# A change to a kernel

A Trainium2 kernel in raw Bass for eight cores. Each change is traced through the code before it is run; then its result is given, and at the end why.

## The kernel

This version passes the check below. Parts that the changes do not touch are left out, as marked.

~~~python
from contextlib import ExitStack
import concourse.bass as bass
from concourse import mybir
F32 = mybir.dt.float32
F32R = mybir.dt.float32r
ALU = mybir.AluOpType
ACT = mybir.ActivationFunctionType
CORES = 8
P = 128
EPS = 1e-5
DMA = 16
TAPS = 4
NS = 16
PACK = {}
_at = 0
for _name, _n in (("g1", 1), ("b1", 1), ("g2", 1), ("b2", 1), ("conv_b", 2),
                  ("dt_b", 2), ("D", 2), ("conv_w", 8), ("ffn_b1", 4), ("A_log", 32)):
    PACK[_name] = (_at, _at + _n)
    _at += _n
PACKED = _at
PE_AT = {"spread_c 2": -2.5, "sum_quad 0": 0.25, "spread_c 3": 1.6667, "spread_c 4": 1.8333, "spread_c 5": 3.25,
         "spread_c 6": 4.25, "spread_c 7": 6.25, "sum_quad 1": 6.75, "sum_quad 2": 10.25, "sum_quad 3": 10.75,
         "out_proj": 11.25, "turn_h": 12.75, "ffn1 0": 13.1, "ffn1 1": 13.2, "ffn2 0": 13.3, "ffn1 2": 13.4,
         "ffn2 1": 13.6, "ffn1 3": 13.7, "ffn2 2": 13.8, "ffn2 3": 13.9, "turn_x": 15.25, "turn_y": 23.25}
DVE_AT = {"scan 0": -10.5, "scan 1": -9.5, "read 0": -8.6667, "read 1": -8.3333, "scan 2": -7.6667,
          "read 2": -7.3333, "scan 3": -6.5, "read 3": -5.75, "scan 4": -5.25, "scan 5": -4.25,
          "scan 6": -3.6667, "read 4": -3.3333, "read 5": -2.6667, "scan 7": -2.3333, "add_quad 0": -0.75,
          "scan 8": -0.5, "scan 9": -0.25, "scan 10": 0.5, "read 6": 1.3333, "read 7": 1.6667, "read 8": 2.2,
          "scan 11": 2.4, "read 9": 2.6, "read 10": 2.8, "scan 12": 3.5, "read 11": 4.3333, "add_quad 1": 4.6667,
          "read 12": 5.5, "scan 13": 6.2, "scan 14": 6.4, "read 13": 6.6, "add_quad 2": 6.8, "read 14": 7.5,
          "scan 15": 8.25, "read 15": 8.5, "add_quad 3": 8.75, "gate": 9.5, "norm2": 10.5, "norm2_end": 11.5,
          "norm3": 13.5, "norm3_end": 14.3333, "split_x": 14.6667, "norm4": 25.5, "norm4_end": 28.5}
ACT_AT = {"split_hi 5": 1.5, "split_down 0": 8.3333, "split_hi 6": 8.6667, "split_down 1": 10.3333,
          "split_down 2": 10.6667, "turned_h": 11.2, "split_hi 7": 11.4, "relu 0": 11.6, "split_down 3": 11.8,
          "relu 1": 12.3333, "relu 2": 12.6667, "relu 3": 13.5, "high_x": 15.5, "split_down 4": 16.5,
          "take_sum": 17.5, "split_down 5": 20.5, "split_down 6": 21.5, "split_down 7": 24.5}
POOL_AT = {"split_lo 2": 1.5, "rsqrt 1 0": 7.25, "split_lo 3": 7.5, "split_lo 4": 7.75, "second 0": 11.3333,
           "rsqrt 2 0": 11.6667, "first 0": 12.25, "split_lo 5": 12.5, "first 1": 12.75, "first 2": 13.25,
           "second 1": 13.5, "second 2": 13.75, "first 3": 14.5, "split_lo 6": 15.0714, "split_down 0": 15.1429,
           "residuals": 15.2143, "rsqrt 1 1": 15.2857, "split_lo 7": 15.3571, "split_down 1": 15.4286,
           "split_down 2": 15.5, "split_down 3": 15.5714, "rsqrt 2 1": 15.6429, "split_down 4": 15.7143,
           "split_down 5": 15.7857, "split_down 6": 15.8571, "split_down 7": 15.9286}
DECAYS = [list(range(16)), [0, 1, 7, 2, 8, 9, 3, 10, 4, 11, 12, 5, 13, 6, 14, 15]]
def placed(table, start, end):
    for key in sorted((k for k, at in table.items() if start <= at < end), key=table.get):
        name, *numbers = key.split()
        yield name, [int(n) for n in numbers]
def build(nc, x, packed, conv_rows, win, xproj, rank_w, wout, w1, w2, ffn_b2, wg, wu, wd, bc_dram, out):
    NCH, L, DM = x.shape
    NE, _, FF = wg.shape
    NJ = L // P
    DI = win.shape[1] // 2
    NT = DI // P
    WIDE = NT * L
    FT = FF // P
    PAIRS = NE * FT // 2
    FFT = w1.shape[1] // P
    BC = 2 * NS
    XP = xproj.shape[1]
    RANK = rank_w.shape[0]
    LO = 64
    STAGE_RING, B_RING, B_SPREAD = 3, 4, 3
    LATE, DA_RING = range(7, NS), NS - 7
    NQ = NS // 2
    NR = NS // 4
    TOTAL = NCH * NS
    SPLITS = range(PAIRS - 2, NCH * PAIRS - 2)
    assert DM == P and NT == 2 and NCH == 2 and NJ == 2 and WIDE == 512
    with ExitStack() as ctx:
        def sb(name, shape, dt=F32):
            return ctx.enter_context(nc.sbuf_tensor(name, shape, dt))
        def bank(name):
            return ctx.enter_context(nc.psum_tensor(name, [P, 512], F32))
        def sem(name):
            return ctx.enter_context(nc.semaphore(name))
# ... lines 76 to 90 left out
        ident = sb("ident", [P, P])
# ... lines 92 to 101 left out
        xc = sb("xc", [P, NCH, WIDE])
        sz = sb("sz", [P, NCH, WIDE])
# ... lines 104 to 107 left out
        with ExitStack() as scans_only:
            dA = scans_only.enter_context(nc.sbuf_tensor("dA", [P, DA_RING, NT, L], F32))
            state = scans_only.enter_context(nc.sbuf_tensor("state", [P, NS, WIDE], F32))
# ... lines 111 to 118 left out
        y2 = win_sb
        x1 = sb("x1", [P, L])
        xs = dt[:, :, 0:L]
        hT = sb("hT", [P, L])
        fh = wconv
        x_hi = sb("x_hi", [P, NCH, L], F32R)
# ... lines 125 to 133 left out
        ps_g = [bank("ps_g0"), bank("ps_g1")]
        ps_u = [bank("ps_u0"), bank("ps_u1")]
        ps_m = bank("ps_m")
        ps_b = bank("ps_b")
        ps_c = bank("ps_c")
        ps_y = bank("ps_y")
# ... lines 140 to 142 left out
        def decay_bank(c, n):
            return ps_dA[n % DA0_RING] if c == 0 else (ps_u[1], ps_g[1])[n] if n < 2 else ps_y
# ... lines 145 to 163 left out
        turned = [sem(f"turned{k}") for k in range(4)]
        xnT_ready, conv_done, z_done, xc_ready, sz_ready = (
            sem("xnT_ready"), sem("conv_done"), sem("z_done"), sem("xc_ready"), sem("sz_ready"))
        z_copied, y_zeroed = sem("z_copied"), sem("y_zeroed")
        xproj_done, bc_ready, dt_done = sem("xproj_done"), sem("bc_ready"), sem("dt_done")
        bc_hi = [sem(f"bc_hi{c}") for c in range(NCH)]
        dt_ready, u_ready = sem("dt_ready"), sem("u_ready")
        b_spread, b_copied, c_spread = sem("b_spread"), sem("b_copied"), sem("c_spread")
        bc_rows = [sem(f"bc_rows{c}") for c in range(NCH)]
        w_first, dA_ready, w_ready, scanned, read_out, y_summed, dx_added, first_added, second_added, quad_added = (
            sem("w_first"), sem("dA_ready"), sem("w_ready"), sem("scanned"), sem("read_out"), sem("y_summed"), sem("dx_added"),
            sem("first_added"), [sem("second_added_pool"), sem("second_added_dve")], sem("quad_added"))
        y2_ready, out_done, x1_ready, xs_ready, hT_ready, xs1_ready = (
            sem("y2_ready"), sem("out_done"), sem("x1_ready"), sem("xs_ready"), sem("hT_ready"), sem("xs1_ready"))
        ffn1_done, fh_ready, ffn2_done, x2_ready = sem("ffn1_done"), sem("fh_ready"), sem("ffn2_done"), sem("x2_ready")
        x_hi_ready, x_lo_ready = sem("x_hi_ready"), sem("x_lo_ready")
# ... lines 180 to 182 left out
        yT_ready, res_ready = sem("yT_ready"), sem("res_ready")
        def col(name, k=0):
            return par[:, PACK[name][0] + k:PACK[name][0] + k + 1]
        def tile(t):
            return slice(t * L, (t + 1) * L)
        def blk(j):
            return slice(j * P, (j + 1) * P)
        def split_turn(e):
            return (e - SPLITS.start // 2) % NE
        def loads_of(q):
            return len([k for k in range(B_SPREAD, q + 1) if k != NQ and k % B_RING == q % B_RING])
        def since(eng, s, value):
            if value > 0:
                eng.wait_ge(s, value)
        def twice(a):
            return a.unsqueeze(1).to_broadcast([P, NT, L])
        def both(a):
            return a.rearrange("p (t l) -> p t l", t=NT)
# ... lines 201 to 211 left out
            def load_down(e):
                sp.dma_start(w_down[:, e, :].rearrange("p (k d) -> p k d", d=DM),
                             wd[e, :, :].rearrange("(k p) d -> p k d", p=P)).then_inc(wd_loaded[e], DMA)
            def store_bc(c):
                sp.wait_ge(bc_rows[c], 1)
                sp.dma_start(bc_dram[c, :, :], bc_raw[0:BC, :]).then_inc(bc_stored, DMA)
                sp.wait_ge(bc_stored, DMA * (c + 1))
# ... lines 219 to 224 left out
            def store(c):
                sp.wait_ge(res_ready, c + 1)
                sp.dma_start(out[c, :, :].rearrange("(j p) d -> p j d", p=P), res[:, c, :, :]).then_inc(stored, DMA)
            def load_x(c):
                sp.dma_start(xf[:, c, :, :], x[c, :, :].rearrange("(j p) d -> p j d", p=P)).then_inc(x_loaded[c], DMA)
# ... lines 230 to 263 left out
        def _(pe):
            mm = nc.tensor.matmul
            def turn(k, c, dst, src):
                for j in range(NJ):
                    last = nc.tensor.transpose(dst[:, blk(j)], src[:, blk(j)], ident[:, :])
                last.then_inc(turned[k], 1)
            def wake(times, dst):
                pe.wait_ge(zeroed, 1)
                for _ in range(times):
                    mm(dst[:, 0:256], idle[:, 0:P], idle[:, :], start=True, stop=True)
            def turn1(c):
                pe.wait_ge(ln_done[0], c + 1)
                pe.wait_ge(ident_made, 1)
                turn(0, c, ps_g[c], xn[:, c, :, :].rearrange("p j d -> p (j d)"))
            def x_in(t):
                if t == 0:
                    pe.wait_ge(xnT_ready, 1)
                    pe.wait_ge(win_loaded, DMA)
                mm(ps_u[t][:, 0:L], win_sb[:, blk(t)], xnT[:, 0, TAPS - 1:], start=True, stop=True).then_inc(xi_done, 1)
# ... lines 283 to 308 left out
            def fold_dt():
                pe.wait_ge(rank_loaded, DMA)
                for t in range(NT):
                    last = mm(ps_m[:, tile(t)], rank_sb[:, blk(t)], rank_sb[:, DI:2 * DI], start=True, stop=True)
                last.then_inc(wdt_done, 1)
# ... lines 314 to 328 left out
            def spread(dst, c, n0, s):
                for i in range(2):
                    last = mm(dst[:, tile(i)], pick_r[:, n0 + i:n0 + i + 1].to_broadcast([XP, P]), bc[:, c, :],
                              start=True, stop=True)
                last.then_inc(s, 1)
            def spread_b(c, q):
                pe.wait_ge(bc_ready, c + 1)
                if c:
                    pe.wait_ge(dt_ready, NT * NCH)
                elif q == 0:
                    pe.wait_ge(sz_ready, 1)
                elif q == 1:
                    pe.wait_ge(dt_ready, NT)
                spread((ps_b, ps_y, ps_m)[q] if c == 0 else ps_m, c, 2 * q, b_spread)
            def spread_c(c, q):
                g = c * NQ + q
                pe.wait_ge(bc_ready, c + 1)
                if g == 0:
                    pe.wait_ge(dt_ready, NT)
                if g == 1:
                    pe.wait_ge(b_copied, 1)
                since(pe, read_out, 2 * (g - 1))
                spread(ps_cs[q % 2], c, NS + 2 * q, c_spread)
            def sum_y(q):
# ... lines 353 to 357 left out
                for n in (2 * q, 2 * q + 1):
                    pe.wait_ge(read_out, n + 1)
                    mm(ps_y[:, :], ident[:, :], state[:, n, :], start=False, stop=n == NS - 1).then_inc(y_summed, 1)
            def sum_quad(r):
                if r == 0:
                    pe.wait_ge(scanned, NS + LATE.start)
                pe.wait_ge(quad_added, r + 1)
                mm(ps_y[:, :], ident[:, :], state[:, 4 * r, :], start=(r == 0), stop=(r == NR - 1)).then_inc(y_summed, 1)
            def add_in(a, dst):
                for j in range(NJ):
                    mm(dst[:, blk(j)], ident[:, :], a[:, j, :], start=(j == 0), stop=False)
            def out_proj(c, dst):
                if c == 0:
                    pe.wait_ge(scanned, NS)
                    add_in(xf[:, c, :, :], dst)
                pe.wait_ge(y2_ready, c + 1)
                pe.wait_ge(tailw_loaded, 3 * DMA)
                for j in range(NJ):
                    for t in range(NT):
                        last = mm(dst[:, blk(j)], y2[:, t * L + j * P:t * L + (j + 1) * P], wout_sb[:, t, :],
                                  start=(c == 1 and j == 0 and t == 0), stop=(j == NJ - 1 and t == NT - 1))
                last.then_inc(out_done, 1)
            def turn23(k, c, dst):
                pe.wait_ge(ln_done[k], c + 1)
                turn(k, c, dst, xn[:, c, :, :].rearrange("p j d -> p (j d)"))
            def ffn1(c, f, dst):
                if f == 0:
                    pe.wait_ge(hT_ready, c + 1)
                if f == 0 and c == 0:
                    pe.wait_ge(scanned, NS + 2)
                mm(dst[:, 0:L], w1_sb[:, blk(f)], hT[:, :], start=True, stop=True).then_inc(ffn1_done, 1)
            def ffn2(c, f, dst):
                pe.wait_ge(fh_ready, FFT * c + f + 1)
# ... lines 391 to 449 left out
            def add_turned(dst):
                pe.wait_ge(yT_ready, NCH)
                for j in range(NJ):
                    mm(dst[:, blk(j)], yT[:, blk(j)], ident[:, :], start=False, stop=False)
            def turn4(c, dst):
                pe.wait_ge(yT_ready, c + 1)
                turn(3, c, dst, yT)
            def beside(start, end):
                for name, (i, *_) in ((name, numbers or [0]) for name, numbers in placed(PE_AT, start, end)):
                    if name == "sum_quad":
                        sum_quad(i)
                    if name == "spread_c":
                        spread_c(1, i)
                    if name == "out_proj":
                        out_proj(1, ps_b)
                    if name == "turn_h":
                        turn23(1, 1, ps_c)
                    if name == "ffn1":
                        ffn1(1, i, (ps_y, ps_b)[i % 2])
                    if name == "ffn2":
                        ffn2(1, i, ps_c)
                    if name == "turn_x":
                        turn23(2, 1, ps_y)
                    if name == "turn_y":
                        turn4(0, ps_b)
# ... lines 475 to 541 left out
        def _(act):
            fn = nc.scalar.activation
            def evac1(c):
                act.wait_ge(turned[0], c + 1)
                act.wait_ge(par_loaded, DMA)
                fn(xnT[:, c, TAPS - 1:], ps_g[c][:, 0:L], ACT.Identity, scale=col("g1"), bias=col("b1")).then_inc(xnT_ready, 1)
# ... lines 548 to 555 left out
            def first_tap():
                act.wait_ge(xi_done, NT)
                fn(sg[:, 0, tile(1)], ps_u[1][:, 0:L], ACT.Copy, scale=col("conv_w", 2 * TAPS - 1)).then_inc(tap_made, 1)
            def copy_z():
                act.wait_ge(z_done, NCH)
                fn(sz[:, 1, :], ps_m[:, :], ACT.Copy).then_inc(z_copied, 1)
            def silu_z(c):
                if c:
                    act.wait_ge(z_copied, 1)
                else:
                    act.wait_ge(z_done, 1)
                fn(sz[:, c, :], sz[:, c, :] if c else ps_b[:, :], ACT.Silu).then_inc(sz_ready, 1)
            def softplus(c):
                nc.scalar.preload_act_table_set("softplus")
                for t in range(NT):
                    act.wait_ge(dt_done, t + 1 if c == 0 else 2 * NT)
                    src = (ps_y, ps_c)[t][:, 0:L] if c == 0 else ps_m[:, tile(t)]
                    fn(dt[:, c, tile(t)], src, ACT.Softplus, bias=col("dt_b", t)).then_inc(dt_ready, 1)
                nc.scalar.preload_act_table_set("exp_and_others")
            def exps(c, n):
                act.wait_ge(dt_ready, NT * (c + 1))
                if n == 0 and c == 0:
                    act.wait_ge(a_made, 1)
                    act.wait_ge(ps_zeroed, DA0_RING - 1)
                if n == DA0_RING - 1 and c == 0:
                    act.wait_ge(ps_zeroed, DA0_RING)
                if c and n == LATE.start:
                    act.wait_ge(zeroed, 3)
                if c == 0:
                    since(act, scanned, n - DA0_RING + 1)
                elif n < 2:
                    act.wait_ge(scanned, NS - 1 + n)
                elif n == 2:
                    act.wait_ge(y_zeroed, 1)
                elif n not in LATE:
                    act.wait_ge(scanned, NS + n)
                for t in range(NT):
                    dst = dA[:, n - LATE.start, t, 1:L] if c and n in LATE else decay_bank(c, n)[:, t * L + 1:(t + 1) * L]
                    last = fn(dst, dt[:, c, t * L + 1:(t + 1) * L], ACT.Exp, scale=a_neg[:, t, n:n + 1])
                last.then_inc(dA_ready, 1)
            def copy_b(c, q):
                if c == 0 and q == 0:
                    act.wait_ge(w_first, 1)
                    fn(b_rep[:, 0, L:2 * L], ps_b[:, L:2 * L], ACT.Copy).then_inc(b_copied, 1)
                else:
                    act.wait_ge(b_spread, c * B_SPREAD + q + 1)
                    if c:
                        act.wait_ge(w_ready, 2 * (NQ - B_RING) + 1)
                    fn(b_rep[:, q, :], (ps_m if c else (ps_b, ps_y, ps_m)[q])[:, :], ACT.Copy).then_inc(b_copied, 1)
            def high_bc():
                act.wait_ge(xproj_done, NCH)
                fn(bc[:, 1, :], ps_m[0:XP, 0:L], ACT.Copy).then_inc(bc_hi[1], 1)
            def rows_bc():
                act.wait_ge(bc_ready, NCH)
                act.wait_ge(bc_stored, DMA)
                fn(bc_raw[0:BC, :], ps_m[0:BC, 0:L], ACT.Copy).then_inc(bc_rows[1], 1)
            def take_wdt():
                act.wait_ge(wdt_done, 1)
                fn(wdt[:, :, :].rearrange("p t n -> p (t n)"), ps_m[:, :], ACT.Copy).then_inc(wdt_ready, 1)
            def diag(t):
                act.wait_ge(ident_made, 1)
                fn(diag_d[:, t, :], ident[:, :], ACT.Copy, scale=col("D", t)).then_inc(diag_made, 1)
            def evac2(c, src):
                act.wait_ge(turned[1], c + 1)
                fn(hT[:, :], src[:, 0:L], ACT.Identity, scale=col("g2"), bias=col("b2")).then_inc(hT_ready, 1)
            def relu(c, f, src):
                act.wait_ge(ffn1_done, FFT * c + f + 1)
                since(act, ffn2_done, c)
                fn(fh[:, f, :], src[:, 0:L], ACT.Relu, bias=col("ffn_b1", f)).then_inc(fh_ready, 1)
            def split_x(c, src):
                act.wait_ge(turned[2], c + 1)
                fn(x_hi[:, c, :], src[:, 0:L], ACT.Copy).then_inc(x_hi_ready, 1)
            def split_hi(e):
                act.wait_ge(stage_loaded[e % STAGE_RING], 2 * DMA * (e // STAGE_RING + 1))
                fn(w_hi[:, e, :, :], w_stage[:, e % STAGE_RING, :, :], ACT.Copy).then_inc(w_hi_made[e], 1)
            def split_down(k):
                e = (SPLITS.start // 2 + k) % NE
                act.wait_ge(scanned, TOTAL)
                act.wait_ge(wd_loaded[e], DMA)
                fn(wd_hi[:, e, :], w_down[:, e, :], ACT.Copy).then_inc(wd_hi_made, 1)
            def silu(c, p):
                g = c * PAIRS + p
                act.wait_ge(gates_full, g + 1)
                since(act, hm_ready, g - 1)
                fn(sg[:, p % 2, :], ps_g[p % 2][:, :], ACT.Silu).then_inc(silu_ready, 1)
            def hm_high(g):
                act.wait_ge(hm_ready, g + 1)
                if g == SPLITS.start:
                    act.wait_ge(y_summed, NS + NR)
                if g - 2 in SPLITS:
                    act.wait_ge(down_done, g - 1)
                    act.wait_ge(hm_lo_ready, g - 1 - SPLITS.start)
                fn(hm_hi[:, g % 2, :], hm[:, g % 2, :], ACT.Copy).then_inc(hm_hi_ready, 1)
            def take_sum(c):
                act.wait_ge(down_done, (PAIRS, SPLITS.stop)[c])
                since(act, turned[3], c)
                fn(yT[:, :], ps_m[:, 0:L], ACT.Copy).then_inc(yT_ready, 1)
            act.dma_start(par[:, :], packed).then_inc(par_loaded, DMA)
            act.dma_start(rank_sb[:, :], rank_w).then_inc(rank_loaded, DMA)
            act.dma_start(b2_rows[:, :], ffn_b2).then_inc(b2_loaded, DMA)
            nc.scalar.preload_act_table_set("exp_and_others")
# ... lines 657 to 689 left out
                if n == 12:
                    copy_b(1, 0)
            copy_z()
            for n in DECAYS[1]:
                exps(1, n)
                if n in (1, LATE.start):
                    split_hi({1: 3, LATE.start: 4}[n])
            nc.scalar.preload_act_table_set("silu_and_others")
            silu_z(1)
            for g in range(NCH * PAIRS):
                c, p = divmod(g, PAIRS)
                silu(c, p)
                if g - 1 in SPLITS:
# ... lines 703 to 718 left out
        def _(dve):
# ... lines 720 to 730 left out
            def ln_norm(k, c, dst, src):
                dve.wait_ge(ln_rstd[k], c + 1)
                for j in range(NJ):
                    last = ts(dst[:, j, :], src[:, blk(j)], mv[:, k, c, j, 0:1], rstd[:, k, c, j:j + 1],
                              ALU.subtract, ALU.mult)
                return last
            def flat(c):
                return xf[:, c, :, :].rearrange("p j d -> p (j d)")
            def norm1(c):
                dve.wait_ge(x_loaded[c], DMA)
                ln_stats(0, c, flat(c))
            def evac1(c):
                dve.wait_ge(turned[0], c + 1)
                dve.wait_ge(par_loaded, DMA)
                ts(xnT[:, c, TAPS - 1:], ps_g[c][:, 0:L], col("g1"), col("b1"), ALU.mult, ALU.add).then_inc(xnT_ready, 1)
            def norm1_end(c):
                ln_norm(0, c, xn[:, c, :, :], flat(c)).then_inc(ln_done[0], 1)
# ... lines 748 to 767 left out
            def low_bc():
                dve.wait_ge(bc_hi[1], 1)
                tt(bc[LO:XP, 1, :], ps_m[LO:XP, 0:L], bc[LO:XP, 1, :].bitcast(F32), ALU.subtract).then_inc(bc_ready, 1)
            def split_bc():
                dve.wait_ge(xproj_done, 1)
                nc.vector.tensor_copy(bc_raw[:, :], ps_m[0:XP, 0:L]).then_inc(bc_rows[0], 1)
                dve.wait_ge(bc_rows[0], 1)
                nc.vector.tensor_copy(bc[:, 0, :], bc_raw[:, :]).then_inc(bc_hi[0], 1)
                dve.wait_ge(bc_hi[0], 1)
                tt(bc[LO:XP, 0, :], ps_m[LO:XP, 0:L], bc[LO:XP, 0, :].bitcast(F32), ALU.subtract).then_inc(bc_ready, 1)
            def dbx():
                dve.wait_ge(u_ready, 1)
                dve.wait_ge(b_spread, 1)
                tt(both(state[:, 0, :]), both(u[:, 0, :]), twice(ps_b[:, 0:L]), ALU.mult).then_inc(w_first, 1)
            def scan(c, n):
                g = c * NS + n
                dve.wait_ge(dA_ready, c * NS + DECAYS[c].index(n) + 1)
                dve.wait_ge(*((w_ready, g) if g else (w_first, 1)))
                decay = dA[:, n - LATE.start, :, :].rearrange("p t l -> p (t l)") if c and n in LATE else decay_bank(c, n)[:, :]
                nc.vector.tensor_tensor_scan(state[:, n, :], decay, state[:, n, :], 0.0, ALU.mult, ALU.add).then_inc(scanned, 1)
            def read(c, n):
                g = c * NS + n
                dve.wait_ge(scanned, g + 1)
                q = n // 2
                dve.wait_ge(c_spread, c * NQ + q + 1)
                tt(both(state[:, n, :]), both(state[:, n, :]), twice(ps_cs[q % 2][:, tile(n % 2)]), ALU.mult).then_inc(read_out, 1)
            def reads(c, q):
                read(c, 2 * q)
                read(c, 2 * q + 1)
            def add_quad(r):
                dve.wait_ge(first_added, r + 1)
                if r == NR - 1:
                    dve.wait_ge(read_out, TOTAL)
                    tt(state[:, 4 * r + 2, :], state[:, 4 * r + 2, :], state[:, 4 * r + 3, :], ALU.add).then_inc(second_added[1], 1)
                    dve.wait_ge(second_added[1], 1)
                else:
                    dve.wait_ge(second_added[0], r + 1)
                tt(state[:, 4 * r, :], state[:, 4 * r, :], state[:, 4 * r + 2, :], ALU.add).then_inc(quad_added, 1)
            def gate(c):
                dve.wait_ge(y_summed, NS + c * NR)
                dve.wait_ge(sz_ready, c + 1)
                dve.wait_ge(z_copied, 1)
                since(dve, out_done, c)
                if c:
                    for t in range(NT):
                        stt(y2[:, tile(t)], xc[:, c, tile(t)], col("D", t), ps_y[:, tile(t)], ALU.mult, ALU.add).then_inc(dx_added, 1)
                    dve.wait_ge(dx_added, NT)
                tt(y2[:, :], y2[:, :] if c else ps_y[:, :], sz[:, c, :], ALU.mult).then_inc(y2_ready, 1)
            def norm2(c, src):
                dve.wait_ge(out_done, c + 1)
                if c:
                    tt(x1[:, :], flat(c), src[:, 0:L], ALU.add).then_inc(x1_ready, 1)
                    dve.wait_ge(x1_ready, 1)
                    src = x1
                ln_stats(1, c, src)
            def norm2_end(c, src):
                dve.wait_ge(turned[0], c + 1)
                ln_norm(1, c, xn[:, c, :, :], src).then_inc(ln_done[1], 1)
            def residuals(src):
                dve.wait_ge(xb_ready, 1)
                tt(xs[:, 0, :], xb[:, 0, :, :].rearrange("p j d -> p (j d)"), src[:, 0:L], ALU.add).then_inc(xs_ready, 1)
            def norm3(c, src):
                dve.wait_ge(ffn2_done, c + 1)
                if c:
                    dve.wait_ge(xs1_ready, 1)
                    tt(x1[:, :], xs[:, c, :], src[:, 0:L], ALU.add).then_inc(x2_ready, 1)
                    dve.wait_ge(x2_ready, 1)
                    src = x1
                ln_stats(2, c, src)
            def norm3_end(c, src):
                dve.wait_ge(turned[1], c + 1)
                ln_norm(2, c, xn[:, c, :, :], src).then_inc(ln_done[2], 1)
            def evac2(c, src):
                dve.wait_ge(turned[1], c + 1)
                ts(hT[:, :], src[:, 0:L], col("g2"), col("b2"), ALU.mult, ALU.add).then_inc(hT_ready, 1)
            def relu(c, f, src):
                dve.wait_ge(ffn1_done, FFT * c + f + 1)
                ts(fh[:, f, :], src[:, 0:L], col("ffn_b1", f), 0.0, ALU.add, ALU.max).then_inc(fh_ready, 1)
            def split_hi(e):
                dve.wait_ge(stage_loaded[e % STAGE_RING], 2 * DMA * (e // STAGE_RING + 1))
                nc.vector.tensor_copy(w_hi[:, e, :, :], w_stage[:, e % STAGE_RING, :, :]).then_inc(w_hi_made[e], 1)
            def high_x(c, src):
                dve.wait_ge(turned[2], c + 1)
                nc.vector.tensor_copy(x_hi[:, c, :], src[:, 0:L]).then_inc(x_hi_ready, 1)
            def split_x(c, src):
                dve.wait_ge(x_hi_ready, c + 1)
                tt(x_lo[:, c, :], src[:, 0:L], x_hi[:, c, :].bitcast(F32), ALU.subtract).then_inc(x_lo_ready, 1)
            def times(c, p):
                g = c * PAIRS + p
# ... lines 857 to 860 left out
                else:
                    since(dve, down_done, g - 1)
                tt(hm[:, p % 2, :], sg[:, p % 2, :], ps_u[p % 2][:, :], ALU.mult).then_inc(hm_ready, 1)
            def hm_low(g):
                dve.wait_ge(hm_hi_ready, g - SPLITS.start + 1)
                if g - 2 in SPLITS:
                    dve.wait_ge(down_done, g - 1)
                tt(hm_lo[:, g % 2, :], hm[:, g % 2, :], hm_hi[:, g % 2, :].bitcast(F32), ALU.subtract).then_inc(hm_lo_ready, 1)
            def norm4(c, src):
                if c == 0:
                    dve.wait_ge(turned[3], 1)
                else:
                    dve.wait_ge(down_done, NCH * PAIRS)
                ln_stats(3, c, src[:, 0:L])
            def norm4_end(c, src):
                ln_norm(3, c, res[:, c, :, :], src[:, 0:L]).then_inc(res_ready, 1)
# ... lines 877 to 906 left out
            def beside(start, end):
                for name, numbers in placed(DVE_AT, start, end):
                    if name == "scan":
                        scan(1, *numbers)
                    if name == "read":
                        read(1, *numbers)
                    if name == "add_quad":
                        add_quad(*numbers)
                    if name == "gate":
                        gate(1)
                    if name == "norm2":
                        norm2(1, ps_b)
                    if name == "norm2_end":
                        norm2_end(1, x1)
                    if name == "norm3":
                        norm3(1, ps_c)
                    if name == "norm3_end":
                        norm3_end(1, x1)
                    if name == "split_x":
                        split_x(1, ps_y)
                    if name == "norm4":
                        norm4(0, ps_b)
                    if name == "norm4_end":
                        norm4_end(0, ps_b)
            beside(-11, -10)
            gate(0)
            dve.wait_ge(y2_ready, 1)
            nc.vector.memset(both(ps_y[:, :])[:, :, 0:1], 0.0).then_inc(y_zeroed, 1)
            beside(-10, -9)
            norm2(0, ps_g[0])
            residuals(ps_g[0])
            beside(-9, -8)
            norm2_end(0, ps_g[0])
            beside(-8, -7)
            evac2(0, ps_u[0])
            beside(-7, -6)
            for f, src in enumerate((ps_g[1], ps_u[1], ps_m, ps_u[0])):
                relu(0, f, src)
                beside(-6 + 0.5 * f, -5.5 + 0.5 * f)
            norm3(0, ps_g[0])
            beside(-4, -3)
            norm3_end(0, ps_g[0])
            beside(-3, -2)
            high_x(0, ps_g[1])
            beside(-2, -1)
            split_x(0, ps_g[1])
            beside(-1, 0)
# ... lines 954 to 962 left out
        def _(pool):
            tt = nc.gpsimd.tensor_tensor
            def rsqrt(k, c):
                pool.wait_ge(ln_var[k], c + 1)
                tt(rstd[:, k, c, :], ve[:, k, c, :], minus_half[:, :], ALU.pow).then_inc(ln_rstd[k], 1)
            def scale_taps():
                pool.wait_ge(win_loaded, DMA)
                pool.wait_ge(taps_loaded, DMA)
                for k in range(TAPS):
                    tt(wconv[:, k, :], win_sb[:, 0:DI], taps[:, k, :], ALU.mult).then_inc(wconv_made, 1)
            def dt_x(c):
                pool.wait_ge(dt_ready, NT * (c + 1))
                tt(u[:, c, :], dt[:, c, :], xc[:, c, :], ALU.mult).then_inc(u_ready, 1)
            def dbx(c, n):
                g = c * NS + n
                pool.wait_ge(u_ready, c + 1)
                q = c * NQ + n // 2
                if q < B_SPREAD:
                    pool.wait_ge(b_copied, q + 1)
                elif q == NQ:
                    pool.wait_ge(b_copied, B_SPREAD + 1)
                else:
                    pool.wait_ge(b_loaded[q % B_RING], DMA * loads_of(q))
                if c:
                    pool.wait_ge(y_summed, n + 1)
                tt(both(state[:, n, :]), both(u[:, c, :]), twice(b_rep[:, q % B_RING, tile(n % 2)]),
                   ALU.mult).then_inc(w_ready, 1)
            def add(r, first, s):
                n = 4 * r + first
                pool.wait_ge(read_out, NS + n + 2)
                tt(state[:, n, :], state[:, n, :], state[:, n + 1, :], ALU.add).then_inc(s, 1)
            def add_bias():
                pool.wait_ge(b2_loaded, DMA)
                for c in range(NCH):
                    pool.wait_ge(x_loaded[c], DMA)
                    tt(xb[:, c, :, :], xf[:, c, :, :], b2_rows[:, :].unsqueeze(1).to_broadcast([P, NJ, DM]),
                       ALU.add).then_inc(xb_ready, 1)
            def residuals():
                pool.wait_ge(xb_ready, NCH)
                pool.wait_ge(x1_ready, 1)
                tt(xs[:, 1, :], x1[:, :], xb[:, 1, :, :].rearrange("p j d -> p (j d)"), ALU.add).then_inc(xs1_ready, 1)
            def split_lo(e):
                pool.wait_ge(w_hi_made[e], 1)
                tt(w_lo[:, e, :, :], w_stage[:, e % STAGE_RING, :, :], w_hi[:, e, :, :].bitcast(F32),
                   ALU.subtract).then_inc(w_lo_made, 1)
            def split_down(k):
                e = (SPLITS.start // 2 + k) % NE
                pool.wait_ge(wd_hi_made, k + 1)
                pool.wait_ge(y_summed, NS + NR)
                tt(wd_lo[:, e, :], w_down[:, e, :], wd_hi[:, e, :].bitcast(F32), ALU.subtract).then_inc(wd_lo_made, 1)
            nc.gpsimd.memset(minus_half[:, :], -0.5).then_inc(consts_made, 1)
            nc.gpsimd.memset(ident[:, :], 0.0).then_inc(pick_steps, 1)
            nc.gpsimd.memset(pick[:, :], 0.0).then_inc(pick_steps, 1)
            pool.wait_ge(consts_made, 1)
            pool.wait_ge(pick_steps, 2)
            nc.gpsimd.affine_select(out=ident[:, :], in_=ident[:, :], compare_op=ALU.not_equal, fill=1.0,
                                    base=0, pattern=[[-1, P]], channel_multiplier=1).then_inc(ident_made, 1)
            rsqrt(0, 0)
            for part in range(2):
                nc.gpsimd.affine_select(out=pick[:, :], in_=pick[:, :], compare_op=ALU.not_equal, fill=1.0,
                                        base=-part * LO, pattern=[[-1, BC]], channel_multiplier=1).then_inc(pick_steps, 1)
                pool.wait_ge(pick_steps, 3 + part)
            pool.wait_ge(ident_made, 1)
            nc.gpsimd.tensor_copy(pick_r[:, :], pick[:, :]).then_inc(consts_made, 1)
            nc.gpsimd.tensor_copy(ident_r[:, :], ident[:, :]).then_inc(consts_made, 1)
            rsqrt(0, 1)
            add_bias()
# ... lines 1030 to 1036 left out
            for n in range(-1, NS):
                if n >= 0:
                    dbx(1, n)
                for name, numbers in placed(POOL_AT, n, n + 1):
                    if name == "rsqrt":
                        rsqrt(*numbers)
                    if name == "first":
                        add(*numbers, 0, first_added)
                    if name == "second":
                        add(*numbers, 2, second_added[0])
                    if name == "split_lo":
                        split_lo(*numbers)
                    if name == "split_down":
# ... lines 1050 to 1054 left out
def kernel(L0_attn_x, L0_attn_in_proj_w, L0_attn_conv_w, L0_attn_conv_b, L0_attn_x_proj_w, L0_attn_dt_proj_w,
# ... lines 1056 to 1061 left out
    def channels(a, tail=1):
        a = np.asarray(a).reshape(-1, P, tail)
        return a.transpose(1, 0, 2).reshape(P, -1)
# ... lines 1065 to 1093 left out
    args = {k: nc.dram_tensor(k, v.shape, mybir.dt.from_np(v.dtype), kind="ExternalInput").ap()
            for k, v in in_maps[0].items()}
    out = nc.dram_tensor("out", in_maps[0]["x"].shape, F32, kind="ExternalOutput").ap()
    bc_dram = nc.dram_tensor("bc_dram", (per, 2 * NS, x.shape[1]), F32).ap()
# ... lines 1098 to 1101 left out
~~~

## The check

Each version is built for the chip and then run in the instruction-level simulator with its race detector on. The run must end, and the outputs must be finite and agree with the reference within bounds. A version can fail by a data race, a semaphore race, a deadlock, NaN or inf, wrong values, a read of memory that it has not written, or a refusal by the build. The simulator fills memory that was never written with NaN and refuses most reads of bytes that still belong to an earlier tile.

## Change 1, to the kernel above

~~~diff
--- before.py
+++ after.py
@@ -18,29 +18,36 @@
     PACK[_name] = (_at, _at + _n)
     _at += _n
 PACKED = _at
-PE_AT = {"spread_c 2": -2.5, "sum_quad 0": 0.25, "spread_c 3": 1.6667, "spread_c 4": 1.8333, "spread_c 5": 3.25,
-         "spread_c 6": 4.25, "spread_c 7": 6.25, "sum_quad 1": 6.75, "sum_quad 2": 10.25, "sum_quad 3": 10.75,
-         "out_proj": 11.25, "turn_h": 12.75, "ffn1 0": 13.1, "ffn1 1": 13.2, "ffn2 0": 13.3, "ffn1 2": 13.4,
-         "ffn2 1": 13.6, "ffn1 3": 13.7, "ffn2 2": 13.8, "ffn2 3": 13.9, "turn_x": 15.25, "turn_y": 23.25}
-DVE_AT = {"scan 0": -10.5, "scan 1": -9.5, "read 0": -8.6667, "read 1": -8.3333, "scan 2": -7.6667,
-          "read 2": -7.3333, "scan 3": -6.5, "read 3": -5.75, "scan 4": -5.25, "scan 5": -4.25,
-          "scan 6": -3.6667, "read 4": -3.3333, "read 5": -2.6667, "scan 7": -2.3333, "add_quad 0": -0.75,
-          "scan 8": -0.5, "scan 9": -0.25, "scan 10": 0.5, "read 6": 1.3333, "read 7": 1.6667, "read 8": 2.2,
-          "scan 11": 2.4, "read 9": 2.6, "read 10": 2.8, "scan 12": 3.5, "read 11": 4.3333, "add_quad 1": 4.6667,
-          "read 12": 5.5, "scan 13": 6.2, "scan 14": 6.4, "read 13": 6.6, "add_quad 2": 6.8, "read 14": 7.5,
-          "scan 15": 8.25, "read 15": 8.5, "add_quad 3": 8.75, "gate": 9.5, "norm2": 10.5, "norm2_end": 11.5,
-          "norm3": 13.5, "norm3_end": 14.3333, "split_x": 14.6667, "norm4": 25.5, "norm4_end": 28.5}
-ACT_AT = {"split_hi 5": 1.5, "split_down 0": 8.3333, "split_hi 6": 8.6667, "split_down 1": 10.3333,
-          "split_down 2": 10.6667, "turned_h": 11.2, "split_hi 7": 11.4, "relu 0": 11.6, "split_down 3": 11.8,
-          "relu 1": 12.3333, "relu 2": 12.6667, "relu 3": 13.5, "high_x": 15.5, "split_down 4": 16.5,
-          "take_sum": 17.5, "split_down 5": 20.5, "split_down 6": 21.5, "split_down 7": 24.5}
-POOL_AT = {"split_lo 2": 1.5, "rsqrt 1 0": 7.25, "split_lo 3": 7.5, "split_lo 4": 7.75, "second 0": 11.3333,
-           "rsqrt 2 0": 11.6667, "first 0": 12.25, "split_lo 5": 12.5, "first 1": 12.75, "first 2": 13.25,
-           "second 1": 13.5, "second 2": 13.75, "first 3": 14.5, "split_lo 6": 15.0714, "split_down 0": 15.1429,
-           "residuals": 15.2143, "rsqrt 1 1": 15.2857, "split_lo 7": 15.3571, "split_down 1": 15.4286,
-           "split_down 2": 15.5, "split_down 3": 15.5714, "rsqrt 2 1": 15.6429, "split_down 4": 15.7143,
-           "split_down 5": 15.7857, "split_down 6": 15.8571, "split_down 7": 15.9286}
-DECAYS = [list(range(16)), [0, 1, 7, 2, 8, 9, 3, 10, 4, 11, 12, 5, 13, 6, 14, 15]]
+PE_AT = {"spread_c 2": -2.5, "spread_c 3": 0.75, "spread_c 4": 3.6667, "spread_c 5": 3.8333, "spread_c 6": 4.75,
+         "spread_c 7": 6.75, "out_proj": 11.25, "turn_h": 12.75, "ffn1 0": 13.1667, "ffn1 1": 13.3333,
+         "ffn2 0": 13.6, "ffn1 2": 13.7, "ffn2 1": 13.8, "ffn1 3": 13.9, "ffn2 2": 14.1667, "ffn2 3": 14.3333,
+         "turn_x": 15.75, "turn_y": 25.75}
+DVE_AT = {"scan 0": -10.5, "scan 1": -9.5, "scan 2": -8.5, "read 0": -7.6667, "read 1": -7.3333, "scan 3": -6.4,
+          "read 2": -5.8, "read 3": -5.2, "scan 4": -4.6, "read 4": -3.6667, "scan 5": -3.3333,
+          "scan 6": -1.6667, "read 5": -1.3333, "scan 7": -0.75, "read 6": -0.5, "scan 8": -0.25, "scan 9": 0.5,
+          "scan 10": 1.3333, "read 7": 1.6667, "read 8": 3.25, "scan 11": 3.5, "read 9": 3.75, "scan 12": 4.5,
+          "scan 13": 5.25, "read 10": 5.5, "read 11": 5.75, "scan 14": 6.1429, "scan 15": 6.2857,
+          "read 12": 6.4286, "read 13": 6.5714, "read 14": 6.7143, "read 15": 6.8571, "dx": 7.5,
+          "add_late": 9.3333, "gate": 9.6667, "norm2": 10.5, "norm2_end": 11.5, "norm3": 13.5, "norm3_end": 14.5,
+          "split_x": 15.5, "norm4": 26.5, "norm4_end": 30.5}
+ACT_AT = {"decay 0": -8.72, "decay 1": -8.44, "decay 7": -8.16, "split_hi 3": -7.88, "split_hi 4": -7.6,
+          "decay 2": -7.32, "decay 8": -7.04, "decay 3": -6.76, "head_h": -6.48, "decay 9": -6.2,
+          "head_relu 0": -5.92, "head_relu 1": -5.64, "head_relu 2": -5.36, "decay 4": -5.08,
+          "head_relu 3": -4.8, "decay 10": -4.52, "decay 11": -4.24, "decay 5": -3.96, "decay 12": -3.68,
+          "decay 13": -3.4, "decay 6": -3.12, "decay 14": -2.84, "head_x": -2.56, "decay 15": -2.28,
+          "split_hi 5": 3.5, "split_down 0": 9.3333, "split_down 1": 9.6667, "split_hi 6": 10.5,
+          "turned_h": 11.25, "split_hi 7": 11.5, "relu 0": 11.75, "split_down 2": 12.25, "relu 1": 12.5,
+          "relu 2": 12.75, "relu 3": 13.3333, "split_down 3": 13.6667, "high_x": 15.5, "split_down 4": 16.5,
+          "take_sum": 17.5, "split_down 5": 18.5, "split_down 6": 20.5, "split_down 7": 27.5}
+POOL_AT = {"split_lo 2": 0.5, "rsqrt 1 0": 6.5, "split_lo 3": 7.3333, "split_lo 4": 7.6667, "acc 1": 8.25,
+           "rsqrt 2 0": 8.5, "acc 2": 8.75, "acc 3": 9.3333, "acc 4": 9.6667, "acc 5": 10.3333, "acc 6": 10.6667,
+           "acc 7": 11.5, "acc 8": 12.5, "acc 9": 13.5, "acc 10": 15.0526, "acc 11": 15.1053,
+           "split_lo 5": 15.1579, "acc 13": 15.2105, "acc 14": 15.2632, "split_lo 6": 15.3158,
+           "residuals": 15.3684, "rsqrt 1 1": 15.4211, "split_lo 7": 15.4737, "split_down 0": 15.5263,
+           "split_down 1": 15.5789, "split_down 2": 15.6316, "split_down 3": 15.6842, "rsqrt 2 1": 15.7368,
+           "split_down 4": 15.7895, "split_down 5": 15.8421, "split_down 6": 15.8947, "split_down 7": 15.9474}
+DECAYS = [list(range(16)), sorted(range(16), key=lambda n: ACT_AT[f"decay {n}"])]
+BANKED = [2, 3, 4, 5, 6, 15]
 def placed(table, start, end):
     for key in sorted((k for k, at in table.items() if start <= at < end), key=table.get):
         name, *numbers = key.split()
@@ -60,9 +67,9 @@
     RANK = rank_w.shape[0]
     LO = 64
     STAGE_RING, B_RING, B_SPREAD = 3, 4, 3
-    LATE, DA_RING = range(7, NS), NS - 7
+    LATE = range(7, NS - 1)
+    DA_RING = len(LATE)
     NQ = NS // 2
-    NR = NS // 4
     TOTAL = NCH * NS
     SPLITS = range(PAIRS - 2, NCH * PAIRS - 2)
     assert DM == P and NT == 2 and NCH == 2 and NJ == 2 and WIDE == 512
@@ -170,9 +177,9 @@
         dt_ready, u_ready = sem("dt_ready"), sem("u_ready")
         b_spread, b_copied, c_spread = sem("b_spread"), sem("b_copied"), sem("c_spread")
         bc_rows = [sem(f"bc_rows{c}") for c in range(NCH)]
-        w_first, dA_ready, w_ready, scanned, read_out, y_summed, dx_added, first_added, second_added, quad_added = (
+        w_first, dA_ready, w_ready, scanned, read_out, y_summed, dx_added, acc_made, late_added = (
             sem("w_first"), sem("dA_ready"), sem("w_ready"), sem("scanned"), sem("read_out"), sem("y_summed"), sem("dx_added"),
-            sem("first_added"), [sem("second_added_pool"), sem("second_added_dve")], sem("quad_added"))
+            sem("acc_made"), sem("late_added"))
         y2_ready, out_done, x1_ready, xs_ready, hT_ready, xs1_ready = (
             sem("y2_ready"), sem("out_done"), sem("x1_ready"), sem("xs_ready"), sem("hT_ready"), sem("xs1_ready"))
         ffn1_done, fh_ready, ffn2_done, x2_ready = sem("ffn1_done"), sem("fh_ready"), sem("ffn2_done"), sem("x2_ready")
@@ -358,11 +365,6 @@
                 for n in (2 * q, 2 * q + 1):
                     pe.wait_ge(read_out, n + 1)
                     mm(ps_y[:, :], ident[:, :], state[:, n, :], start=False, stop=n == NS - 1).then_inc(y_summed, 1)
-            def sum_quad(r):
-                if r == 0:
-                    pe.wait_ge(scanned, NS + LATE.start)
-                pe.wait_ge(quad_added, r + 1)
-                mm(ps_y[:, :], ident[:, :], state[:, 4 * r, :], start=(r == 0), stop=(r == NR - 1)).then_inc(y_summed, 1)
             def add_in(a, dst):
                 for j in range(NJ):
                     mm(dst[:, blk(j)], ident[:, :], a[:, j, :], start=(j == 0), stop=False)
@@ -456,8 +458,6 @@
                 turn(3, c, dst, yT)
             def beside(start, end):
                 for name, (i, *_) in ((name, numbers or [0]) for name, numbers in placed(PE_AT, start, end)):
-                    if name == "sum_quad":
-                        sum_quad(i)
                     if name == "spread_c":
                         spread_c(1, i)
                     if name == "out_proj":
@@ -585,10 +585,10 @@
                     since(act, scanned, n - DA0_RING + 1)
                 elif n < 2:
                     act.wait_ge(scanned, NS - 1 + n)
-                elif n == 2:
+                elif n == BANKED[0]:
                     act.wait_ge(y_zeroed, 1)
-                elif n not in LATE:
-                    act.wait_ge(scanned, NS + n)
+                elif n in BANKED:
+                    act.wait_ge(scanned, NS + BANKED[BANKED.index(n) - 1] + 1)
                 for t in range(NT):
                     dst = dA[:, n - LATE.start, t, 1:L] if c and n in LATE else decay_bank(c, n)[:, t * L + 1:(t + 1) * L]
                     last = fn(dst, dt[:, c, t * L + 1:(t + 1) * L], ACT.Exp, scale=a_neg[:, t, n:n + 1])
@@ -641,7 +641,7 @@
             def hm_high(g):
                 act.wait_ge(hm_ready, g + 1)
                 if g == SPLITS.start:
-                    act.wait_ge(y_summed, NS + NR)
+                    act.wait_ge(dx_added, NT)
                 if g - 2 in SPLITS:
                     act.wait_ge(down_done, g - 1)
                     act.wait_ge(hm_lo_ready, g - 1 - SPLITS.start)
@@ -650,6 +650,18 @@
                 act.wait_ge(down_done, (PAIRS, SPLITS.stop)[c])
                 since(act, turned[3], c)
                 fn(yT[:, :], ps_m[:, 0:L], ACT.Copy).then_inc(yT_ready, 1)
+            def before_pairs(start, end):
+                for name, numbers in placed(ACT_AT, start, end):
+                    if name == "decay":
+                        exps(1, *numbers)
+                    if name == "split_hi":
+                        split_hi(*numbers)
+                    if name == "head_h":
+                        evac2(0, ps_u[0])
+                    if name == "head_relu":
+                        relu(0, *numbers, (ps_g[1], ps_u[1], ps_m, ps_u[0])[numbers[0]])
+                    if name == "head_x":
+                        split_x(0, ps_g[1])
             act.dma_start(par[:, :], packed).then_inc(par_loaded, DMA)
             act.dma_start(rank_sb[:, :], rank_w).then_inc(rank_loaded, DMA)
             act.dma_start(b2_rows[:, :], ffn_b2).then_inc(b2_loaded, DMA)
@@ -690,12 +702,10 @@
                 if n == 12:
                     copy_b(1, 0)
             copy_z()
-            for n in DECAYS[1]:
-                exps(1, n)
-                if n in (1, LATE.start):
-                    split_hi({1: 3, LATE.start: 4}[n])
+            before_pairs(-9, -2)
             nc.scalar.preload_act_table_set("silu_and_others")
             silu_z(1)
+            before_pairs(-2, 0)
             for g in range(NCH * PAIRS):
                 c, p = divmod(g, PAIRS)
                 silu(c, p)
@@ -794,25 +804,26 @@
             def reads(c, q):
                 read(c, 2 * q)
                 read(c, 2 * q + 1)
-            def add_quad(r):
-                dve.wait_ge(first_added, r + 1)
-                if r == NR - 1:
-                    dve.wait_ge(read_out, TOTAL)
-                    tt(state[:, 4 * r + 2, :], state[:, 4 * r + 2, :], state[:, 4 * r + 3, :], ALU.add).then_inc(second_added[1], 1)
-                    dve.wait_ge(second_added[1], 1)
-                else:
-                    dve.wait_ge(second_added[0], r + 1)
-                tt(state[:, 4 * r, :], state[:, 4 * r, :], state[:, 4 * r + 2, :], ALU.add).then_inc(quad_added, 1)
-            def gate(c):
-                dve.wait_ge(y_summed, NS + c * NR)
-                dve.wait_ge(sz_ready, c + 1)
-                dve.wait_ge(z_copied, 1)
-                since(dve, out_done, c)
-                if c:
-                    for t in range(NT):
-                        stt(y2[:, tile(t)], xc[:, c, tile(t)], col("D", t), ps_y[:, tile(t)], ALU.mult, ALU.add).then_inc(dx_added, 1)
-                    dve.wait_ge(dx_added, NT)
-                tt(y2[:, :], y2[:, :] if c else ps_y[:, :], sz[:, c, :], ALU.mult).then_inc(y2_ready, 1)
+            def gate0():
+                dve.wait_ge(y_summed, NS)
+                dve.wait_ge(sz_ready, 1)
+                tt(y2[:, :], ps_y[:, :], sz[:, 0, :], ALU.mult).then_inc(y2_ready, 1)
+            def dx():
+                dve.wait_ge(acc_made, NS - 5)
+                dve.wait_ge(out_done, 1)
+                for t in range(NT):
+                    stt(y2[:, tile(t)], xc[:, 1, tile(t)], col("D", t), state[:, 0, tile(t)], ALU.mult, ALU.add).then_inc(dx_added, 1)
+            def add_late():
+                dve.wait_ge(acc_made, NS - 3)
+                dve.wait_ge(dx_added, NT)
+                tt(y2[:, :], y2[:, :], state[:, NS - 4, :], ALU.add).then_inc(late_added, 1)
+            def gate1():
+                dve.wait_ge(read_out, TOTAL)
+                dve.wait_ge(late_added, 1)
+                tt(y2[:, :], y2[:, :], state[:, NS - 1, :], ALU.add).then_inc(late_added, 1)
+                dve.wait_ge(late_added, 2)
+                dve.wait_ge(sz_ready, NCH)
+                tt(y2[:, :], y2[:, :], sz[:, 1, :], ALU.mult).then_inc(y2_ready, 1)
             def norm2(c, src):
                 dve.wait_ge(out_done, c + 1)
                 if c:
@@ -837,18 +848,9 @@
             def norm3_end(c, src):
                 dve.wait_ge(turned[1], c + 1)
                 ln_norm(2, c, xn[:, c, :, :], src).then_inc(ln_done[2], 1)
-            def evac2(c, src):
-                dve.wait_ge(turned[1], c + 1)
-                ts(hT[:, :], src[:, 0:L], col("g2"), col("b2"), ALU.mult, ALU.add).then_inc(hT_ready, 1)
-            def relu(c, f, src):
-                dve.wait_ge(ffn1_done, FFT * c + f + 1)
-                ts(fh[:, f, :], src[:, 0:L], col("ffn_b1", f), 0.0, ALU.add, ALU.max).then_inc(fh_ready, 1)
             def split_hi(e):
                 dve.wait_ge(stage_loaded[e % STAGE_RING], 2 * DMA * (e // STAGE_RING + 1))
                 nc.vector.tensor_copy(w_hi[:, e, :, :], w_stage[:, e % STAGE_RING, :, :]).then_inc(w_hi_made[e], 1)
-            def high_x(c, src):
-                dve.wait_ge(turned[2], c + 1)
-                nc.vector.tensor_copy(x_hi[:, c, :], src[:, 0:L]).then_inc(x_hi_ready, 1)
             def split_x(c, src):
                 dve.wait_ge(x_hi_ready, c + 1)
                 tt(x_lo[:, c, :], src[:, 0:L], x_hi[:, c, :].bitcast(F32), ALU.subtract).then_inc(x_lo_ready, 1)
@@ -910,10 +912,12 @@
                         scan(1, *numbers)
                     if name == "read":
                         read(1, *numbers)
-                    if name == "add_quad":
-                        add_quad(*numbers)
+                    if name == "dx":
+                        dx()
+                    if name == "add_late":
+                        add_late()
                     if name == "gate":
-                        gate(1)
+                        gate1()
                     if name == "norm2":
                         norm2(1, ps_b)
                     if name == "norm2_end":
@@ -929,7 +933,7 @@
                     if name == "norm4_end":
                         norm4_end(0, ps_b)
             beside(-11, -10)
-            gate(0)
+            gate0()
             dve.wait_ge(y2_ready, 1)
             nc.vector.memset(both(ps_y[:, :])[:, :, 0:1], 0.0).then_inc(y_zeroed, 1)
             beside(-10, -9)
@@ -938,16 +942,11 @@
             beside(-9, -8)
             norm2_end(0, ps_g[0])
             beside(-8, -7)
-            evac2(0, ps_u[0])
-            beside(-7, -6)
-            for f, src in enumerate((ps_g[1], ps_u[1], ps_m, ps_u[0])):
-                relu(0, f, src)
-                beside(-6 + 0.5 * f, -5.5 + 0.5 * f)
+            beside(-7, -4)
             norm3(0, ps_g[0])
             beside(-4, -3)
             norm3_end(0, ps_g[0])
             beside(-3, -2)
-            high_x(0, ps_g[1])
             beside(-2, -1)
             split_x(0, ps_g[1])
             beside(-1, 0)
@@ -987,10 +986,11 @@
                     pool.wait_ge(y_summed, n + 1)
                 tt(both(state[:, n, :]), both(u[:, c, :]), twice(b_rep[:, q % B_RING, tile(n % 2)]),
                    ALU.mult).then_inc(w_ready, 1)
-            def add(r, first, s):
-                n = 4 * r + first
-                pool.wait_ge(read_out, NS + n + 2)
-                tt(state[:, n, :], state[:, n, :], state[:, n + 1, :], ALU.add).then_inc(s, 1)
+            def acc(k):
+                total = 0 if k < NS - 4 else NS - 4
+                pool.wait_ge(read_out, NS + k + 1)
+                since(pool, acc_made, k - 1 - (k > NS - 4))
+                tt(state[:, total, :], state[:, total, :], state[:, k, :], ALU.add).then_inc(acc_made, 1)
             def add_bias():
                 pool.wait_ge(b2_loaded, DMA)
                 for c in range(NCH):
@@ -1008,7 +1008,7 @@
             def split_down(k):
                 e = (SPLITS.start // 2 + k) % NE
                 pool.wait_ge(wd_hi_made, k + 1)
-                pool.wait_ge(y_summed, NS + NR)
+                pool.wait_ge(dx_added, NT)
                 tt(wd_lo[:, e, :], w_down[:, e, :], wd_hi[:, e, :].bitcast(F32), ALU.subtract).then_inc(wd_lo_made, 1)
             nc.gpsimd.memset(minus_half[:, :], -0.5).then_inc(consts_made, 1)
             nc.gpsimd.memset(ident[:, :], 0.0).then_inc(pick_steps, 1)
@@ -1040,10 +1040,8 @@
                 for name, numbers in placed(POOL_AT, n, n + 1):
                     if name == "rsqrt":
                         rsqrt(*numbers)
-                    if name == "first":
-                        add(*numbers, 0, first_added)
-                    if name == "second":
-                        add(*numbers, 2, second_added[0])
+                    if name == "acc":
+                        acc(*numbers)
                     if name == "split_lo":
                         split_lo(*numbers)
                     if name == "split_down":
~~~

### Trace

Step 1, hunks in order.
- Tables: `sum_quad`, `add_quad`, `first` and `second` go; `dx`, `add_late`, `acc` and `decay` come. Scans, reads and spreads move. `DECAYS[1]` becomes 0,1,7,2,8,3,9,4,10,11,5,12,13,6,14,15. `BANKED` is new.
- `LATE` is 7..14 and `DA_RING` is 8, so `dA` falls from 18432 to 16384 bytes per partition and decay 15 goes to `ps_y`.
- Semaphores `acc_made` and `late_added` replace three names.
- PE loses `sum_quad`.
- ACT: `exps` waits change; `hm_high` waits on `dx_added`; `before_pairs` takes over `evac2(0)`, `relu(0,f)` and the high part of x.
- DVE: `gate` splits into `gate0`, `dx`, `add_late` and `gate1`; the moved helpers go.
- Pool: `acc` replaces `add`; `split_down` waits on `dx_added`.

Step 2, decay banks. For c=1, n=2..6 and 15 use `ps_y`. The wait `scanned, NS + BANKED[BANKED.index(n) - 1] + 1` gives 19 for n=3, 20 for 4, 22 for 6 and 23 for 15. Scans run in numeric order, so 23 means that scan 6 has finished reading `ps_y`. Does decay 15 have zeros at columns 0 and 256? `exps` writes only 1:L of each half, and the memset behind `y_zeroed` set both columns, which no printed line then overwrites. Decay 14 uses `dA` slot 7, inside 8 slots. Decay 7 is the first `LATE` one, so its `zeroed, 3` wait comes first.

Step 3, can ACT and DVE block each other before the pairs? ACT: decays 0, 1, 7, 2 (`y_zeroed`), 8, 3 (scan 2), `head_h`. DVE runs `gate0`, memset, scans 0 to 2, then `norm2_end(0)`, which leads to `turned[1]`; scan 2 needs `dA_ready` 16+3+1=20, met by decay 2. `head_h` therefore comes. Relus 0 to 2, decay 4 (needs scan 3; scan 3 needs decay 3 at index 5, issued before `head_h`), relu 3. DVE's scan 4 needs decay 4, and then `norm3(0)` needs the relus: all are ahead on ACT. Decay 5 needs scan 4. Decay 6 needs scan 5, after `norm3(0)`. `head_x` needs `norm3_end(0)`, which follows scan 5 and read 4. Decay 15 needs scan 6, which needs decay 6. `split_x(0)` follows on DVE. No cycle in the printed order.

Step 4, Pool against scans. dbx(1,n) raises `w_ready` to 16+n, and scan n waits for that value. Acc 1 and 2 stand before dbx 9 and need reads 1 and 2, which precede scan 9. Acc 7 precedes dbx 12 and needs read 7 (1.6667), ahead of scan 12 (4.5). Acc 9 precedes dbx 14; read 9 (3.75) is ahead of scan 14. `rsqrt 2 0` follows acc 1 and `split_lo 4`; `split_hi` 3 and 4 are on ACT before `head_h`. So `norm3_end(0)` gets its rstd.

Step 5, the accumulation. Reads stay in numeric order, so `read_out, NS + k + 1` names read k. Acc 1 waits 0, acc 2 waits `acc_made` 1, acc 11 waits 10. There is no acc 12. Acc 13 has total 12 and waits 13-1-1=11, acc 14 waits 12. The final count is 13. `dx` waits 11 (state 0 holds 0..11), `add_late` waits 13 (state 12 holds 12..14), and `gate1` adds state 15 after `read_out, TOTAL`. All sixteen terms enter once. The y2 chain waits on `dx_added`, `late_added` 1, then 2: every read-after-write has a semaphore.

Step 6, memory reused after `scans_only`. The split buffers appear to take this space; their allocation is left out. `hm_high` and `split_down` formerly waited for the end of all state sums. Now `dx_added, NT` only proves states 0..11 dead. Is that enough? `dA` is 16384 bytes. With 2 pairs per expert, `wd_hi` and `wd_lo` come to 8·512·4 = 16384 each, and `hm_hi` and `hm_lo` to 4096 each. Placed in that order, `wd_hi` covers `dA` exactly, `wd_lo` states 0..7, `hm_hi` 8 and 9, `hm_lo` 10 and 11. That fits the wait exactly, and `wd_hi` fits its `scanned, TOTAL`. The order itself is unprinted, so this remains an inference.

Step 7, `gate0` drops `z_copied`. Which reader did it protect? `copy_z` reads `ps_m`, and PE writes `ps_m` in `ffn1(0,2)`. That matmul now follows `hT_ready` from ACT's `evac2(0)`, behind `copy_z` on the same queue; the Trainium skill's PSUM page calls ScalarE's queue strict FIFO. This path keeps that matmul behind `copy_z`. `y2` is also `win_sb`, read by the z matmuls. PE's matmuls complete in program order, by the same page, so `y_summed, NS` covers them if the z matmuls precede the last `sum_y`; that order is left out.

Step 8, spreads against reads. Read 6 (DVE -0.5) needs `spread_c 3` at PE 0.75. By then `split_x(0)` is past, and PE's first pair needs nothing later from DVE in the printed lines; the former code had the same one-interval lead at read 10 (2.8 against 3.25). `spread_c 7` needs `read_out` 28, met by read 11 (5.75), before read 14. `spread_c 6` needs 26, met by read 9.

Step 9, the later tail. `ffn1(1,0)` into `ps_y` follows `hT_ready` 2, behind `gate1` and so behind scan 15. `ffn2 0` (13.6) precedes `ffn1 2` (13.7), and `ffn2 1` precedes `ffn1 3`, so `fh_ready` guards each bank's reuse. `norm3` (13.5) waits on PE 14.3333, which needs relu 3 at ACT 13.3333: no loop seen. `split_x` 15.5 follows `high_x` 15.5, and `turn_x` 15.75 follows `norm3_end` 14.5.

Step 10, operands. Pool adds touch SBUF only. `stt` takes SBUF inputs and a pointer scalar. ACT writes `x_hi` as float32r, as `split_x` already does for c=1. No printed line keeps a removed name.

Step 11, weighing. No fault is found. The riskiest new access is ACT's write of `hm_hi` over summed states while states 12 to 15 live; `act.wait_ge(dx_added, NT)` closes it under the layout of step 6. The next is `gate0`'s write over `win_sb`. Both lean on unseen lines, but the counts fit. The forecast is a pass.

Verdict before the run: it passes the check (chance of passing: 80 in 100).

### Result

The version passed the check. It also gave the right result on a Trainium2 chip.

## Why change 1 passed

A near version deadlocked:

~~~text
DeadlockException: Deadlock detected!
simulate(): machine quiescent with 29 timeline(s) still parked — deadlock:
  core 0 I-125: parked on SemWait { wait: SyncWait { sync_type: semaphore, id: 222, ant_name: Some("res_ready"), wait_mode: sem_ge_imm, wait_value: Some(1), wait_reg: None }, receive_overhead_ns: 0 }
  core 0 I-1353: parked on SemWait { wait: SyncWait { sync_type: semaphore, id: 196, ant_name: Some("scanned"), wait_mode: sem_ge_imm, wait_value: Some(23), wait_reg: None }, receive_overhead_ns: 8 }
[cut]
~~~

From that version to this one:

~~~diff
--- before.py
+++ after.py
@@ -19,32 +19,32 @@
     _at += _n
 PACKED = _at
-PE_AT = {"spread_c 2": -2.5, "spread_c 3": 1.6667, "spread_c 4": 1.8333, "spread_c 5": 3.25, "spread_c 6": 4.25,
-         "spread_c 7": 6.25, "out_proj": 11.25, "turn_h": 12.75, "ffn1 0": 13.1, "ffn1 1": 13.2, "ffn2 0": 13.3,
-         "ffn1 2": 13.4, "ffn2 1": 13.6, "ffn1 3": 13.7, "ffn2 2": 13.8, "ffn2 3": 13.9, "turn_x": 15.25,
-         "turn_y": 23.25}
-DVE_AT = {"scan 0": -10.5, "scan 1": -9.5, "read 0": -8.6667, "read 1": -8.3333, "scan 2": -7.6667,
-          "read 2": -7.3333, "scan 3": -6.5, "read 3": -5.75, "scan 4": -5.25, "scan 5": -4.25,
-          "scan 6": -3.6667, "read 4": -3.3333, "read 5": -2.6667, "scan 7": -2.3333, "scan 8": -0.5,
-          "scan 9": -0.25, "scan 10": 0.5, "read 6": 1.3333, "read 7": 1.6667, "read 8": 2.2, "scan 11": 2.4,
-          "read 9": 2.6, "read 10": 2.8, "scan 12": 3.5, "read 11": 4.3333, "read 12": 5.5, "scan 13": 6.2,
-          "scan 14": 6.4, "read 13": 6.6, "read 14": 7.5, "scan 15": 8.25, "dx": 8.26, "read 15": 8.5,
-          "add_late": 8.55, "gate": 9.5, "norm2": 10.5, "norm2_end": 11.5, "norm3": 13.5, "norm3_end": 14.3333,
-          "split_x": 14.6667, "norm4": 25.5, "norm4_end": 28.5}
-ACT_AT = {"decay 0": -8, "decay 1": -7.75, "split_hi 3": -7.6, "decay 7": -7.5, "decay 2": -7.25, "decay 8": -7,
-          "split_hi 4": -6.9, "decay 9": -6.75, "decay 3": -6.5, "decay 10": -6.25, "decay 4": -6,
-          "head_h": -5.8, "decay 11": -5.75, "decay 12": -5.5, "decay 5": -5.25, "head_relu 0": -5.1,
-          "decay 13": -5, "head_relu 1": -4.85, "decay 6": -4.75, "head_relu 2": -4.6, "decay 15": -4.5,
-          "head_relu 3": -4.35, "decay 14": -4.25, "head_x": -1.5, "split_hi 5": 1.5, "split_down 0": 8.3333,
-          "split_hi 6": 8.6667, "split_down 1": 10.3333, "split_down 2": 10.6667, "turned_h": 11.2,
-          "split_hi 7": 11.4, "relu 0": 11.6, "split_down 3": 11.8, "relu 1": 12.3333, "relu 2": 12.6667,
-          "relu 3": 13.5, "high_x": 15.5, "split_down 4": 16.5, "take_sum": 17.5, "split_down 5": 20.5,
-          "split_down 6": 21.5, "split_down 7": 24.5}
-POOL_AT = {"split_lo 2": 1.5, "rsqrt 1 0": 7.25, "split_lo 3": 7.5, "split_lo 4": 7.75, "acc 1": 8.6,
-           "acc 2": 9.15, "acc 3": 9.7, "acc 4": 10.25, "acc 5": 10.8, "acc 6": 11.35, "rsqrt 2 0": 11.6667,
-           "acc 7": 11.9, "acc 8": 12.45, "split_lo 5": 12.5, "acc 9": 13, "acc 10": 13.55, "acc 11": 14.1,
-           "acc 13": 15.03, "acc 14": 15.04, "split_lo 6": 15.0714, "split_down 0": 15.1429, "residuals": 15.2143,
-           "rsqrt 1 1": 15.2857, "split_lo 7": 15.3571, "split_down 1": 15.4286, "split_down 2": 15.5,
-           "split_down 3": 15.5714, "rsqrt 2 1": 15.6429, "split_down 4": 15.7143, "split_down 5": 15.7857,
-           "split_down 6": 15.8571, "split_down 7": 15.9286}
+PE_AT = {"spread_c 2": -2.5, "spread_c 3": 0.75, "spread_c 4": 3.6667, "spread_c 5": 3.8333, "spread_c 6": 4.75,
+         "spread_c 7": 6.75, "out_proj": 11.25, "turn_h": 12.75, "ffn1 0": 13.1667, "ffn1 1": 13.3333,
+         "ffn2 0": 13.6, "ffn1 2": 13.7, "ffn2 1": 13.8, "ffn1 3": 13.9, "ffn2 2": 14.1667, "ffn2 3": 14.3333,
+         "turn_x": 15.75, "turn_y": 25.75}
+DVE_AT = {"scan 0": -10.5, "scan 1": -9.5, "scan 2": -8.5, "read 0": -7.6667, "read 1": -7.3333, "scan 3": -6.4,
+          "read 2": -5.8, "read 3": -5.2, "scan 4": -4.6, "read 4": -3.6667, "scan 5": -3.3333,
+          "scan 6": -1.6667, "read 5": -1.3333, "scan 7": -0.75, "read 6": -0.5, "scan 8": -0.25, "scan 9": 0.5,
+          "scan 10": 1.3333, "read 7": 1.6667, "read 8": 3.25, "scan 11": 3.5, "read 9": 3.75, "scan 12": 4.5,
+          "scan 13": 5.25, "read 10": 5.5, "read 11": 5.75, "scan 14": 6.1429, "scan 15": 6.2857,
+          "read 12": 6.4286, "read 13": 6.5714, "read 14": 6.7143, "read 15": 6.8571, "dx": 7.5,
+          "add_late": 9.3333, "gate": 9.6667, "norm2": 10.5, "norm2_end": 11.5, "norm3": 13.5, "norm3_end": 14.5,
+          "split_x": 15.5, "norm4": 26.5, "norm4_end": 30.5}
+ACT_AT = {"decay 0": -8.72, "decay 1": -8.44, "decay 7": -8.16, "split_hi 3": -7.88, "split_hi 4": -7.6,
+          "decay 2": -7.32, "decay 8": -7.04, "decay 3": -6.76, "head_h": -6.48, "decay 9": -6.2,
+          "head_relu 0": -5.92, "head_relu 1": -5.64, "head_relu 2": -5.36, "decay 4": -5.08,
+          "head_relu 3": -4.8, "decay 10": -4.52, "decay 11": -4.24, "decay 5": -3.96, "decay 12": -3.68,
+          "decay 13": -3.4, "decay 6": -3.12, "decay 14": -2.84, "head_x": -2.56, "decay 15": -2.28,
+          "split_hi 5": 3.5, "split_down 0": 9.3333, "split_down 1": 9.6667, "split_hi 6": 10.5,
+          "turned_h": 11.25, "split_hi 7": 11.5, "relu 0": 11.75, "split_down 2": 12.25, "relu 1": 12.5,
+          "relu 2": 12.75, "relu 3": 13.3333, "split_down 3": 13.6667, "high_x": 15.5, "split_down 4": 16.5,
+          "take_sum": 17.5, "split_down 5": 18.5, "split_down 6": 20.5, "split_down 7": 27.5}
+POOL_AT = {"split_lo 2": 0.5, "rsqrt 1 0": 6.5, "split_lo 3": 7.3333, "split_lo 4": 7.6667, "acc 1": 8.25,
+           "rsqrt 2 0": 8.5, "acc 2": 8.75, "acc 3": 9.3333, "acc 4": 9.6667, "acc 5": 10.3333, "acc 6": 10.6667,
+           "acc 7": 11.5, "acc 8": 12.5, "acc 9": 13.5, "acc 10": 15.0526, "acc 11": 15.1053,
+           "split_lo 5": 15.1579, "acc 13": 15.2105, "acc 14": 15.2632, "split_lo 6": 15.3158,
+           "residuals": 15.3684, "rsqrt 1 1": 15.4211, "split_lo 7": 15.4737, "split_down 0": 15.5263,
+           "split_down 1": 15.5789, "split_down 2": 15.6316, "split_down 3": 15.6842, "rsqrt 2 1": 15.7368,
+           "split_down 4": 15.7895, "split_down 5": 15.8421, "split_down 6": 15.8947, "split_down 7": 15.9474}
 DECAYS = [list(range(16)), sorted(range(16), key=lambda n: ACT_AT[f"decay {n}"])]
 BANKED = [2, 3, 4, 5, 6, 15]
~~~

The easiest break is the single in-order ACT queue, which now carries the first chunk's `evac2`, relus and `x_hi` copy among the decays. Decay 15 uses `ps_y` and waits `scanned, NS + BANKED[BANKED.index(n) - 1] + 1`, that is 16+6+1 = 23: scan 6 must be done. On DVE, scan 6 stands behind `norm3(0, ps_g[0])`, which waits `ffn2_done`; `ffn2` waits `fh_ready`, so all four head relus must come first.

In the near version "decay 15" sits at -4.5 and "head_relu 3" at -4.35, with "scan 6" at -3.6667, after `norm3`. ACT holds at decay 15, relu 3 is never issued, `norm3` never passes and scan 6 never runs: a cycle. The message shows I-1353 parked on `scanned` 23. Of the printed waits only decay 15 and DVE's read 6 ask for 23, and read 6 stands behind scan 6 on its own queue, so by the printed lines this is ACT's decay 15. The `res_ready` 1 wait is likely only the output store downstream.

Here "head_relu 3" is at -4.8, ahead of decay 6 (-3.12) and decay 15 (-2.28). Decay 15 also follows "head_x" (-2.56), and scan 6 (-1.6667) runs before `split_x(0, ps_g[1])`, so nothing ahead of scan 6 needs ACT work placed after decay 15. The rule comes from the code's waits plus strict FIFO on ScalarE and VectorE, which the Trainium skill's PSUM page states.

The trace in hindsight. The forecast was right. Step 3 decided it: it walks ACT and DVE through the relus, `norm3(0)`, decay 6, `head_x` and decay 15, which includes the links (relu 3, `norm3(0)`, scan 6, decay 15) that closed on themselves in the near version; step 2 gave the value 23.

One false detail in step 3: "DVE runs `gate0`, memset, scans 0 to 2". `beside(-11, -10)` runs scan 0 before `gate0()`; scans 1 and 2 come after the memset. The conclusion survives.

Step 6 rests on a guessed layout and step 7 partly on a left-out matmul order. The pass settles for the simulator that the `dx_added` wait frees enough memory and that `gate0` may overwrite `win_sb`. Step 11 named only memory reuse as risky and not the ACT order, where the near version broke.

To carry over. When waiting work from several chains is merged onto one in-order engine by a placement table, check for each blocking entry that nothing placed after it on that queue is needed, through the other engines, to meet its wait.
